# A change to a kernel

A Trainium2 kernel in Tile for eight cores. Each change is traced through the code before it is run; then its result is given, and at the end why.

## The inputs

From the reference program:

~~~python
kernel_name = 'mk_recurrent_d2_jaxref_r8_a2907b'
~~~

The reference program's inputs, by name, type and shape, before any split over the cores:

~~~text
L0_attn_inputs: bfloat16 [16, 512, 128]
L0_attn_Wq: bfloat16 [128, 128]
L0_attn_bq: bfloat16 [128]
L0_ffn_phi_w: bfloat16 [2048, 128]
L0_ffn_phi_b: bfloat16 [2048]
L0_ffn_expert_w: bfloat16 [64, 128, 128]
L0_ffn_expert_b: bfloat16 [64, 128]
L1_attn_W_in: bfloat16 [128, 128]
L1_attn_W_ig: bfloat16 [128, 128]
L1_attn_b_ig: bfloat16 [128]
L1_attn_W_rg: bfloat16 [128, 128]
L1_attn_b_rg: bfloat16 [128]
L1_attn_lam: bfloat16 [128]
L1_attn_W_out: bfloat16 [128, 128]
L1_attn_h0: bfloat16 [1, 1, 128]
L1_attn_norm_w: bfloat16 [128]
L1_ffn_W_r: bfloat16 [128, 128]
L1_ffn_W_k: bfloat16 [128, 128]
L1_ffn_W_v: bfloat16 [128, 128]
L1_ffn_mu_r: bfloat16 [128]
L1_ffn_mu_k: bfloat16 [128]
~~~

## The kernel

This version passes the check below. Parts that the changes do not touch are left out, as marked.

~~~python
import numpy as np
import ml_dtypes
from concourse import mybir, bass
from concourse.libnrt import PhysicalAddress, get_dma_mask_from_physical, logical_to_physical_core_id
AF = mybir.ActivationFunctionType
ALU = mybir.AluOpType
AX = mybir.AxisListType
F32 = mybir.dt.float32
BF = mybir.dt.bfloat16
I32 = mybir.dt.int32
ENG = mybir.EngineType
SQD = float(1.0 / np.sqrt(np.float32(128.0)))
def input_shard_spec():
    ax = ("core_a", "core_b", "hbm")
    return {
        "L0_attn_inputs": (ax, None, None),
        "L0_ffn_expert_w": (ax, None, None),
        "L0_ffn_expert_b": (ax, None),
    }
def _table():
    k = np.arange(128)
    ident = np.eye(128)
# ... lines 23 to 25 left out
    avg = np.full((128, 128), 1.0 / 128)
# ... lines 27 to 32 left out
def kernel(tc, ins, outs):
    nc = tc.nc
    V, S, G, T = nc.vector, nc.scalar, nc.gpsimd, nc.tensor
    out = outs[0]
    groups = [list(range(8))]
# ... lines 38 to 45 left out
    ):
        with tc.manual_schedule(engines={ENG.PE, ENG.DVE, ENG.Activation, ENG.Pool}):
            wrm = sb.tile([128, 256], BF, name="wrm")
            G.memset(wrm[:], 0.0)
            xt = sb.tile([128, 8, 128], BF, name="xt")
            xv = ins["L0_attn_inputs"].rearrange("b (p t) d -> p b (t d)", t=4)
            ph = sb.tile([128, 16, 128], BF, name="ph")
            phv = ins["L0_ffn_phi_w"].rearrange("(j p) d -> p j d", p=128)
            ct = sb.tile([128, 804], BF, name="ct")
# ... lines 55 to 60 left out
            pbr = sb.tile([16, 128], BF, name="pbr")
# ... lines 62 to 64 left out
            vec = sb.tile([5, 128], BF, name="vec")
            names = ("L0_attn_bq", "L1_attn_b_ig", "L1_attn_b_rg", "L1_attn_lam", "L1_attn_h0", "L1_attn_norm_w", "L1_ffn_mu_r", "L1_ffn_mu_k")
            def load_row(i, tile, row):
                src = ins[names[i]]
                src = src[0] if names[i] == "L1_attn_h0" else src[:].unsqueeze(0)
                nc.sync.dma_start(out=tile[row:row + 1, :], in_=src)
            vec3 = sb.tile([3, 128], BF, name="vec3")
            for i in range(3):
                load_row(5 + i, vec3, i)
            wst = sb.tile([128, 7, 128], BF, name="wst")
# ... lines 75 to 78 left out
            wq = sb.tile([128, 128], BF, name="wq")
            nc.sync.dma_start(out=wq[:], in_=ins["L0_attn_Wq"][:, :])
            nc.sync.dma_start(out=ct[:, 292:804], in_=table[:, 292:804])
            ew = sb.tile([128, 8, 128], BF, name="ew")
            nc.sync.dma_start(out=ew[:], in_=ins["L0_ffn_expert_w"].rearrange("n d h -> d n h"))
            eb = sb.tile([8, 128], BF, name="eb")
            nc.sync.dma_start(out=eb[:], in_=ins["L0_ffn_expert_b"][:, :])
            pbrow = sb.tile([1, 2048], BF, name="pbrow")
# ... lines 87 to 94 left out
            eps5 = sb.tile([128, 1], F32, name="eps5")
            G.memset(eps5[:], 1e-5)
            eps6 = sb.tile([128, 1], F32, name="eps6")
            G.memset(eps6[:], 1e-6)
            lnq = sb.tile([128, 1], F32, name="lnq")
            G.memset(lnq[:], float(np.log(0.25)))
            eps8 = sb.tile([128, 1], F32, name="eps8")
            G.memset(eps8[:], 1e-8)
            mhalf = sb.tile([128, 8], F32, name="mhalf")
            G.memset(mhalf[:], -0.5)
            identf = sb.tile([128, 128], F32, name="identf")
            ttm = sb.tile([128, 2, 4, 128], BF, name="ttm")
            G.memset(ttm[:], 0.0)
            VV = sb.tile([128, 8, 128], BF, name="VV")
            xTs = []
            for b in range(2):
                xT = sb.tile([128, 4, 130], BF, name=f"xT{b}")
                G.memset(xT[:, :, 0:2], 0.0)
                xTs.append(xT)
            xn = sb.tile([128, 8, 128], BF, name="xn")
            mv = sb.tile([128, 8, 2], F32, name="mv")
            rstd = sb.tile([128, 8], F32, name="rstd")
            lnv = sb.tile([128, 8], F32, name="lnv")
            xnT = sb.tile([128, 1024], BF, name="xnT")
            phB = sb.tile([128, 16, 128], BF, name="phB")
            pbT = sb.tile([128, 16], F32, name="pbT")
            st0 = sb.tile([128, 8, 6], F32, name="st0")
            pbp = sb.tile([16, 32, 4], BF, name="pbp")
            wp = pl.tile([128, 256], F32, tag="l", name="wp")
            for i in range(22):
                T.matmul(wp[:], wrm[:, 0:128], wrm[:], start=True, stop=True)
            def stats(ts):
                for t in ts:
                    V.bn_stats(st0[:, t, :], xt[:, t, :])
                for t in ts:
                    V.bn_aggr(mv[:, t, :], st0[:, t, :])
            def norm(b):
                sl = slice(4 * b, 4 * b + 4)
                S.activation(lnv[:, sl], mv[:, sl, 1], AF.Ln, bias=eps5[:])
                S.activation(rstd[:, sl], lnv[:, sl], AF.Exp, scale=-0.5)
            def xnorm(b):
                for t in (4 * b + 3, 4 * b, 4 * b + 1, 4 * b + 2):
                    eng = G if t == 7 else V
                    eng.tensor_scalar(xn[:, t, :], xt[:, t, :], mv[:, t, 0:1], rstd[:, t:t + 1], ALU.subtract, ALU.mult)
            def xturn(b):
                tp = px.tile([128, 512], BF, tag="x")
                for t in range(4):
                    T.transpose(tp[:, 128 * t:128 * t + 128], xn[:, 4 * b + t, :], ident)
                V.tensor_copy(xnT[:, 512 * b:512 * b + 512], tp[:])
            def phiturn(g, eng):
                tp = pt.tile([128, 4, 128], BF, tag="t")
                for j in range(4):
                    T.transpose(tp[:, j, :], ph[:, 4 * g + j, :], ident)
                o, i_ = phB[:, 4 * g:4 * g + 4, :].rearrange("d j (p l) -> d j l p", l=4), tp[:].rearrange("d j (l p) -> d j l p", l=4)
                if eng is S:
                    S.copy(o, i_)
                else:
                    V.tensor_copy(o, i_)
            fs = sb.tile([128, 5], F32, name="fs")
            fa = sb.tile([128, 1], F32, name="fa")
            fm = sb.tile([1, 1], F32, name="fm")
            fi = sb.tile([1, 1], I32, name="fi")
# ... lines 157 to 165 left out
            bp = pz.tile([128, 16], BF, tag="z")
# ... lines 167 to 169 left out
        EB = sb.tile([128, 16, 1024], BF, name="EB")
        XS = sb.tile([128, 8, 256], BF, name="XS")
        XR = sb.tile([128, 8, 256], BF, name="XR")
        YA = sb.tile([128, 8, 256], BF, name="YA")
        OG = [[sb.tile([128, 8, 256], BF, name=f"OG{b}{h}") for h in range(2)] for b in range(2)]
        with tc.collective(replica_groups=groups, shared_outs=[XR[:], YA[:], OG[0][0][:], OG[0][1][:], OG[1][0][:], OG[1][1][:]], sems=6) as cc:
            dds = {}
            xps_ = {}
            def logits(j, hs=(0, 1)):
                for h in hs:
                    lp = pl.tile([128, 512], F32, tag="l")
                    T.matmul(lp[:], phB[:, j, :], xnT[:, 512 * h:512 * h + 512], start=True, stop=True)
                    S.activation(EB[:, j, 512 * h:512 * h + 512], lp[:], AF.Exp, bias=pbT[:, j:j + 1])
            def turn(j):
                tp = pt.tile([128, 8, 128], BF, tag="t")
                zt = pz.tile([128, 32], F32, tag="z")
                for z in range(8):
                    T.transpose(tp[:, z, :], EB[:, j, 128 * z:128 * z + 128], ident)
                    T.matmul(zt[:, 4 * z:4 * z + 4], EB[:, j, 128 * z:128 * z + 128], zdm, start=True, stop=True)
                rd = wk.tile([128, 32], BF, tag="rd")
                with nc.allow_low_precision(reason="reciprocal of the group sum, a bf16 factor"):
                    V.reciprocal(rd[:], zt[:])
                dd = wk.tile([128, 8, 128], BF, tag="dd")
                V.tensor_tensor(dd[:].rearrange("z t (p l) -> z t p l", l=4), tp[:].rearrange("z t (p l) -> z t p l", l=4),
                                rd[:].rearrange("z (t l) -> z t l", l=4).unsqueeze(2).broadcast_to([128, 8, 32, 4]), ALU.mult)
                dds[j] = dd
            def gatherx(j):
                if j % 4 == 0:
                    xps_[0] = px.tile([128, 4, 128], F32, tag="x", name=f"xp{j}")
                dd = dds.pop(j)
                for z in range(8):
                    T.matmul(xps_[0][:, j % 4, :], xn[:, z, :], dd[:, z, :], start=(z == 0), stop=(z == 7))
                if j % 4 == 3:
                    r = j // 2 - 1
                    S.copy(XS[:, r:r + 2, :].rearrange("d r f -> d (r f)"), xps_[0][:].rearrange("d j f -> d (j f)"))
            QT = sb.tile([128, 1024], BF, name="QT")
            QN = sb.tile([128, 1024], BF, name="QN")
            vc = sb.tile([128, 9], F32, name="vc")
            def qkv(k):
                b = k // 2
                bs = slice(512 * b, 512 * b + 512)
                if k == 0:
                    vps2 = pz.tile([128, 5], BF, tag="z")
                    T.transpose(vps2[:], vec[:], ident[0:5, 0:5])
                    V.tensor_copy(vc[:, 0:5], vps2[:])
                    V.tensor_scalar(vc[:, 8:9], vps2[:, 0:1], -SQD, None, ALU.mult)
                qp = pz.tile([128, 512], F32, tag="z")
                if k % 2 == 0:
                    T.matmul(qp[:], wq[:], xnT[:, bs], start=True, stop=True)
                    S.activation(QT[:, bs], qp[:], AF.Identity, bias=vc[:, 0:1])
                    S.activation(QN[:, bs], qp[:], AF.Identity, scale=-SQD, bias=vc[:, 8:9])
                else:
                    T.matmul(qp[:], ones[0:1, :], vec[0:1, :].unsqueeze(1).broadcast_to([1, 4, 128]), start=True, stop=False, skip_group_check=True)
                    for t in range(4):
                        T.matmul(qp[:, 128 * t:128 * t + 128], xnT[:, 512 * b + 128 * t:512 * b + 128 * t + 128], wq[:], start=False, stop=(t == 3), skip_group_check=True)
                    S.copy(VV[:, 4 * b:4 * b + 4, :], qp[:].rearrange("p (t d) -> p t d", t=4))
            wT = sb.tile([128, 9, 128], BF, name="wT")
            hb = sb.tile([128, 2], F32, name="hb")
            la = sb.tile([128, 1], F32, name="la")
            c4 = sb.tile([128, 1], F32, name="c4")
            omu = sb.tile([128, 2], F32, name="omu")
            def weights():
                V.tensor_scalar(hb[:], vc[:, 1:3], 0.5, None, ALU.mult)
                V.tensor_scalar(la[:], vc[:, 3:4], -80.0, None, ALU.max)
                S.activation(la[:], la[:], AF.Exp, scale=-1.0)
                V.tensor_scalar(la[:], la[:], 1.0, None, ALU.add)
                V.reciprocal(la[:], la[:])
                S.activation(la[:], la[:], AF.Ln, bias=eps8[:])
                V.tensor_scalar(c4[:], la[:], 4.0, None, ALU.mult)
            wps_ = {}
            def weights2(k):
                if k == 0:
                    vps3 = pz.tile([128, 3], BF, tag="z")
                    T.transpose(vps3[:], vec3[:], ident[0:3, 0:3])
                    V.tensor_copy(vc[:, 5:8], vps3[:])
                    wps_[0] = px.tile([128, 8, 128], BF, tag="x", name="wps")
                    for i in range(7):
                        T.transpose(wps_[0][:, i, :], wst[:, i, :], ident)
                    V.tensor_scalar(omu[:], vc[:, 6:8], -1.0, 1.0, ALU.mult, ALU.add)
                    return
                wps = wps_[0]
                if k == 1:
                    V.tensor_scalar(wT[:, 0, :], wps[:, 0, :], 0.5, None, ALU.mult)
                    V.tensor_copy(wT[:, 1:3, :], wps[:, 1:3, :])
                    S.activation(wT[:, 4, :], wps[:, 4, :], AF.Copy, scale=vc[:, 6:7])
                    S.activation(wT[:, 5, :], wps[:, 4, :], AF.Copy, scale=omu[:, 0:1])
                else:
                    V.tensor_scalar(wT[:, 3, :], wps[:, 3, :], vc[:, 5:6], None, ALU.mult)
                    V.tensor_copy(wT[:, 8, :], wps[:, 6, :])
                    S.activation(wT[:, 6, :], wps[:, 5, :], AF.Copy, scale=vc[:, 7:8])
                    S.activation(wT[:, 7, :], wps[:, 5, :], AF.Copy, scale=omu[:, 1:2])
            pE = [sb.tile([128, 4, 512], BF, name=f"pE{b}") for b in range(2)]
            pT = [sb.tile([128, 4, 4, 128], BF, name=f"pT{b}") for b in range(2)]
            mxs = [sb.tile([128, 4], F32, name=f"mx{b}") for b in range(2)]
            rsum = [sb.tile([128, 4], F32, name=f"rsum{b}") for b in range(2)]
            sps = {}
            def eprob(b, i, pool, tag):
                sp = pool.tile([128, 512], F32, tag=tag, name=f"sp{b}{i}")
                T.matmul(sp[:], QN[:, 512 * b + 128 * i:512 * b + 128 * i + 128], QT[:, 512 * b:512 * b + 512], start=True, stop=True)
                V.tensor_reduce(mxs[b][:, i:i + 1], sp[:], AX.X, ALU.min)
                sps[b, i] = sp
            def eexp(b, i):
                S.activation(pE[b][:, i, :], sps.pop((b, i))[:], AF.Exp, scale=-1.0, bias=mxs[b][:, i:i + 1], accum_out=rsum[b][:, i:i + 1])
            def eturn(b, h, eng=V):
                tp = pt.tile([128, 2, 4, 128], BF, tag="t")
                for i in range(2):
                    for k in range(4):
                        T.transpose(tp[:, i, k, :], pE[b][:, 2 * h + i, 128 * k:128 * k + 128], ident)
                o = pT[b][:, 2 * h:2 * h + 2, :, :]
                if eng is S:
                    S.copy(o, tp[:])
                else:
                    V.tensor_copy(o, tp[:])
            def safety(q):
                if q < 4:
                    jk = wk.tile([128, 512], BF, tag="jq")
                    S.activation(jk[:], ph[:, 4 * q:4 * q + 4, :].rearrange("p j d -> p (j d)"), AF.Square, scale=4.0, accum_out=fs[:, q:q + 1])
                elif q == 4:
                    jk = wk.tile([128, 512], BF, tag="jq")
                    S.activation(jk[:, 0:16], pbT[:], AF.Square, accum_out=fs[:, 4:5])
                    V.tensor_copy(identf[:], ident)
                elif q == 5:
                    V.tensor_reduce(fa[:], fs[:], AX.X, ALU.add)
                    fp = pz.tile([1, 128], F32, tag="z")
                    T.transpose(fp[:], fa[:], identf[:])
                    V.reduce_max(fm[:], fp[:], axis=AX.X)
                    V.tensor_scalar(fi[:], fm[:], 400.0, None, ALU.is_ge)
            with tc.manual_schedule(engines={ENG.PE, ENG.DVE, ENG.Activation, ENG.Pool}):
# ... lines 298 to 302 left out
                for j in range(16):
# ... lines 304 to 315 left out
                        safety(j - 2)
                    if 8 <= j < 12:
                        qkv(j - 8)
                    if j == 13:
                        weights()
                    if j >= 12:
                        eprob(0, j - 12, px, "x")
                gatherx(15)
                eexp(0, 3)
            rv = nc.values_load(fi[:], min_val=0, max_val=1)
            with tc.If(rv):
                lg = wk.tile([128, 2048], F32, tag="lg", bufs=1)
                ls = wk.tile([128, 2048], F32, tag="ls", bufs=1)
                cb = wk.tile([128, 2048], BF, tag="cb", bufs=1)
                xs = wk.tile([128, 2048], F32, tag="xs", bufs=1)
                V.memset(xs[:], 0.0)
                full = lambda a: a[:].rearrange("z (j p l) -> z j p l", j=16, l=4)
                with tc.For_i(0, 1024, 128) as t0:
                    for q in range(4):
                        lp = pl.tile([128, 512], F32, tag="l")
                        T.matmul(lp[:], xnT[:, bass.ds(t0, 128)], phB[:, 4 * q:4 * q + 4, :], start=True, stop=False)
                        T.matmul(lp[:].rearrange("z (j p l) -> z j p l", j=4, l=4), ones[0:1, :],
                                 pbrow[:, 512 * q:512 * q + 512].rearrange("o (j l p) -> o j p l", j=4, l=4), start=False, stop=True)
                        V.tensor_copy(lg[:, 512 * q:512 * q + 512], lp[:])
                    for d in range(2):
# ... lines 341 to 348 left out
                        m = wk.tile([128, n], F32, tag=f"fm{d}", bufs=1)
# ... lines 350 to 356 left out
                        if d == 0:
                            for q in range(4):
                                xq = px.tile([128, 512], F32, tag="x")
                                T.matmul(xq[:], xn[:].rearrange("p t d -> p (t d)")[:, bass.ds(t0, 128)], cb[:, 512 * q:512 * q + 512], start=True, stop=True)
                                V.tensor_tensor(xs[:, 512 * q:512 * q + 512], xs[:, 512 * q:512 * q + 512], xq[:], ALU.add)
                        else:
                            for h in range(2):
                                tp = pt.tile([128, 8, 128], BF, tag="t")
# ... lines 365 to 368 left out
            inc = cc.remote_dma_broadcast_einops(XR[:], XS[:], remote_sem=cc.sems[0], rearrange="R p S f -> S p R f")
            cc.wait_inc(cc.sems[0], inc, acquire=[XR[:]])
            RC = sb.tile([128, 1024], BF, name="RC")
            zps = [pz.tile([128, 4, 32], F32, tag="z", name=f"zp{b}") for b in range(2)]
            def zmm(b, ts):
                for t in ts:
                    for j in range(16):
                        T.matmul(zps[b][:, t, :], EB[:, j, 512 * b + 128 * t:512 * b + 128 * t + 128], zcm, start=(j == 0), stop=(j == 15))
            rcfs = {}
            ysb = sb.tile([128, 256], BF, name="ysb")
            def combine(b):
                rcf = wk.tile([128, 128], F32, tag="rcf")
                rcfs[b] = rcf
                S.activation(rcf[:], zps[b][:].rearrange("z t p -> z (t p)"), AF.Ln)
                rcb = wk.tile([128, 4, 32], BF, tag="rcb")
                S.activation(rcb[:].rearrange("z t p -> z (t p)"), rcf[:], AF.Exp, scale=-1.0)
                return rcb
            def rcturn(b, rcb):
                rcx = wk.tile([128, 4, 32, 4], BF, tag="rcx", name=f"rcx{b}")
                V.tensor_copy(rcx[:], rcb[:].unsqueeze(3).broadcast_to([128, 4, 32, 4]))
                rp = pt.tile([128, 512], BF, tag="t")
                for t in range(4):
                    T.transpose(rp[:, 128 * t:128 * t + 128], rcx[:, t].rearrange("z p l -> z (p l)"), ident)
                V.tensor_copy(RC[:, 512 * b:512 * b + 512], rp[:])
            def cmul(b, js, eng):
                for j in js:
                    o = EB[:, j:j + 2, 512 * b:512 * b + 512]
                    eng.tensor_tensor(o, o, RC[:, 512 * b:512 * b + 512].unsqueeze(1).broadcast_to([128, 2, 512]), ALU.mult)
            sat = sb.tile([128, 8, 128], BF, name="sat")
            def attend(b, h):
                op = pt.tile([128, 2, 128], F32, tag="t")
                for g in range(2):
                    for k in range(4):
                        T.matmul(op[:, g, :], pT[b][:, 2 * h + g, k, :], VV[:, 4 * b + k, :], start=(k == 0), stop=(k == 3))
                if h == 0:
                    V.tensor_scalar(rsum[b][:], rsum[b][:], 2.0, None, ALU.mult)
                    V.reciprocal(rsum[b][:], rsum[b][:])
                for g in range(2):
                    c = 2 * h + g
                    S.activation(sat[:, 4 * b + c, :], op[:, g, :], AF.Copy, scale=rsum[b][:, c:c + 1])
            winT, wigT, wrgT, woutT, wrA, wrB, wkA, wkB, wvT = (wT[:, i, :] for i in range(9))
            def expert():
                yield
                xc = sb.tile([128, 256], BF, name="xc")
                xps = px.tile([128, 256], F32, tag="x")
                for r in range(8):
                    T.matmul(xps[:], ident, XR[:, r, :], start=(r == 0), stop=(r == 7))
                V.tensor_scalar(xc[:], xps[:], -33000.0, 65000.0, ALU.max, ALU.min)
                yield
                cps = px.tile([128, 256], F32, tag="x")
                T.matmul(cps[:], cent, xc[:], start=True, stop=True)
                xsq = sb.tile([128, 256], BF, name="xsq")
                S.activation(xsq[:], cps[:], AF.Square)
                yield
                vps = pz.tile([128, 256], F32, tag="z")
                T.matmul(vps[:], avg, xsq[:], start=True, stop=True)
                lnx = sb.tile([128, 256], F32, name="lnx")
                S.activation(lnx[:], vps[:], AF.Ln, bias=eps5[:])
                S.activation(lnx[:], lnx[:], AF.Exp, scale=-0.5)
                yield
                xh = sb.tile([128, 256], F32, name="xh")
                V.tensor_tensor(xh[:], cps[:], lnx[:], ALU.mult)
                S.activation(xh[:], xh[:], AF.Exp, scale=2.0)
                yield
                S.activation(xh[:], xh[:], AF.Ln, bias=1.0)
                S.activation(xh[:], xh[:], AF.Exp, scale=-1.0)
                for l in range(4):
                    V.tensor_scalar(ttm[:, :, l, :].rearrange("d i (p l) -> d i p l", l=4)[:, :, :, l],
                                    xh[:].rearrange("d (i p l) -> d i p l", i=2, l=4)[:, :, :, l], -2.0, 1.0, ALU.mult, ALU.add)
                yield
                yps = px.tile([128, 256], F32, tag="x")
                for i in range(2):
                    T.matmul(yps[:, 128 * i:128 * i + 128], sel[:, 128 * i:128 * i + 128], eb[:], start=(i == 0), stop=False, skip_group_check=True)
                for i in range(2):
                    for l in range(4):
                        T.matmul(yps[:, 128 * i:128 * i + 128], ttm[:, i, l, :], ew[:, 4 * i + l, :], start=False, stop=(l == 3), skip_group_check=True)
                V.tensor_copy(ysb[:], yps[:])
                inc = cc.remote_dma_broadcast_einops(YA[:], ysb[:], remote_sem=cc.sems[1], repeat="R p f -> S p R f")
                cc.wait_inc(cc.sems[1], inc, acquire=[YA[:]])
            with tc.manual_schedule(engines={ENG.PE, ENG.DVE, ENG.Activation, ENG.Pool}):
                ex = expert()
                eprob(1, 0, pl, "l")
                eprob(1, 1, pl, "l")
                zmm(0, (0, 1))
                eexp(1, 0)
                eprob(1, 2, pl, "l")
                eexp(1, 1)
                zmm(0, (2, 3))
                eprob(1, 3, pl, "l")
                eexp(1, 2)
                r0 = combine(0)
                eexp(1, 3)
                next(ex)
                next(ex)
                rcturn(0, r0)
                next(ex)
                eturn(0, 0)
                next(ex)
                cmul(0, (0,), V)
                cmul(0, (12, 14), G)
                next(ex)
                eturn(0, 1)
                zmm(1, range(4))
                cmul(0, (2,), V)
                next(ex)
                r1 = combine(1)
                tdm = sb.tile([128, 1], F32, name="tdm")
                S.activation(tdm[:], rcfs[1][:, 0:1], AF.Tanh)
                for _ in ex:
                    pass
                rcturn(1, r1)
                cmul(0, (4,), V)
                attend(0, 0)
                eturn(1, 0)
                cmul(0, (6,), V)
                cmul(1, (10, 12, 14), G)
                attend(0, 1)
                eturn(1, 1)
                cmul(0, (8, 10), V)
                attend(1, 0)
                attend(1, 1)
                cmul(1, (0, 2, 4, 6, 8), V)
            x1 = sb.tile([128, 8, 128], BF, name="x1")
            x2 = [[sb.tile([128, 256], BF, name=f"x2{b}{h}") for h in range(2)] for b in range(2)]
            mv1 = sb.tile([128, 8, 2], F32, name="mv1")
            ve1 = sb.tile([128, 8], F32, name="ve1")
            rs1 = sb.tile([128, 8], F32, name="rs1")
            st_ = [dict() for _ in range(2)]
            yps_ = {}
            xns_ = {}
            sgs_ = {}
            def ymm(b, ts):
                for t in ts:
                    if t % 2 == 0:
                        yps_[b, t // 2] = (px if b else pl).tile([128, 2, 128], F32, tag="x" if b else "l", name=f"yp{b}{t}")
                    yp = yps_[b, t // 2]
                    for j in range(16):
                        tt0 = 512 * b + 128 * t
                        T.matmul(yp[:, t % 2, :], EB[:, j, tt0:tt0 + 128], YA[:, j // 2, 128 * (j % 2):128 * (j % 2) + 128], start=(j == 0), stop=(j == 15))
            def ygate(b, h):
                yp = yps_[b, h]
                th = wk.tile([128, 2, 128], BF, tag="th")
                S.activation(th[:], yp[:], AF.Tanh, scale=0.5)
                sg = wk.tile([128, 2, 128], BF, tag="sg")
                V.scalar_tensor_tensor(sg[:], th[:], 1.0, yp[:], ALU.add, ALU.mult)
                sgs_[b, h] = sg
            def yadd(b, h):
                sl = slice(4 * b + 2 * h, 4 * b + 2 * h + 2)
                sg = sgs_.pop((b, h))
                V.tensor_tensor(sg[:], sg[:], sat[:, sl, :], ALU.mult)
                V.tensor_tensor(x1[:, sl, :], sg[:], xt[:, sl, :], ALU.add)
            def ystat(b, h):
                t0 = 4 * b + 2 * h
                sl = slice(t0, t0 + 2)
                for t in (t0, t0 + 1):
                    V.bn_stats(st0[:, t, :], x1[:, t, :])
                for t in (t0, t0 + 1):
                    V.bn_aggr(mv1[:, t, :], st0[:, t, :])
                V.tensor_scalar(ve1[:, sl], mv1[:, sl, 1], 1e-5, None, ALU.add)
                G.tensor_tensor(rs1[:, sl], ve1[:, sl], mhalf[:, sl], ALU.pow)
            def ynorm(b, h):
                xn1 = wk.tile([128, 2, 128], BF, tag="xn1", name=f"xn1{b}{h}")
                for k in range(2):
                    t = 4 * b + 2 * h + k
                    V.tensor_scalar(xn1[:, k, :], x1[:, t, :], mv1[:, t, 0:1], rs1[:, t:t + 1], ALU.subtract, ALU.mult)
                xns_[b, h] = xn1
            def yturn(b, h):
                tp = pt.tile([128, 2, 128], BF, tag="t")
                for k in range(2):
                    T.transpose(tp[:, k, :], xns_[b, h][:, k, :], ident)
                V.tensor_copy(xTs[b][:, 2 * h:2 * h + 2, 2:130], tp[:])
            nat = "p (q t) -> p t q"
            def gate_mm(b):
                xT = xTs[b]
                cur = [xT[:, t, 2:130] for t in range(4)]
                prv = [xT[:, 3, 1:129], cur[0], cur[1], cur[2]]
                gr = pl.tile([128, 512], F32, tag="l", name=f"gr{b}")
                for t in range(4):
                    T.matmul(gr[:, 128 * t:128 * t + 128], wrgT, cur[t], start=True, stop=True)
                kp = px.tile([128, 512], F32, tag="x", name=f"kp{b}")
                for t in range(4):
                    T.matmul(kp[:, 128 * t:128 * t + 128], wkA, cur[t], start=True, stop=False)
                    T.matmul(kp[:, 128 * t:128 * t + 128], wkB, prv[t], start=False, stop=True)
                gi = pt.tile([128, 512], F32, tag="t", name=f"gi{b}")
                for t in range(4):
                    T.matmul(gi[:, 128 * t:128 * t + 128], wigT, cur[t], start=True, stop=True)
                rp = pl.tile([128, 512], F32, tag="l", name=f"rp{b}")
                for t in range(4):
                    T.matmul(rp[:, 128 * t:128 * t + 128], cur[t], wrA, start=True, stop=False)
                    T.matmul(rp[:, 128 * t:128 * t + 128], prv[t], wrB, start=False, stop=True)
                gp = pz.tile([128, 512], F32, tag="z", name=f"gp{b}")
                for t in range(4):
                    T.matmul(gp[:, 128 * t:128 * t + 128], winT, cur[t], start=True, stop=True)
                st_[b].update(gr=gr, kp=kp, gi=gi, rp=rp, gp=gp)
            def new(b, n, dt=BF):
                st_[b][n] = wk.tile([128, 512], dt, tag=n, name=f"{n}{b}")
                return st_[b][n][:]
            def g_thr(b):
                S.activation(new(b, "thr", F32).rearrange(nat, t=4), st_[b]["gr"][:].rearrange("p (t q) -> p t q", t=4), AF.Tanh, scale=0.5, bias=hb[:, 1:2])
            def g_kr(b, eng):
                if eng is S:
                    S.activation(new(b, "kr"), st_[b]["kp"][:], AF.Relu)
                else:
                    V.tensor_scalar(new(b, "kr"), st_[b]["kp"][:], 0.0, None, ALU.max)
            def g_ka(b):
                kr = st_[b]["kr"][:]
                V.tensor_tensor(new(b, "ka"), kr, kr, ALU.mult)
            def g_a2(b):
                aa = st_[b]["aa"][:]
                G.tensor_tensor(new(b, "a2", F32), aa, aa, ALU.mult)
            def g_a2m(b):
                a2 = st_[b]["a2"][:]
                V.tensor_scalar(a2, a2, -1.0, 1.0, ALU.mult, ALU.add)
            def g_thi(b):
                S.activation(new(b, "thi"), st_[b]["gi"][:], AF.Tanh, scale=0.5, bias=hb[:, 0:1])
            def g_thf(b):
                S.activation(new(b, "thf"), st_[b]["rp"][:], AF.Tanh, scale=0.5)
            def g_ix(b):
                V.scalar_tensor_tensor(new(b, "ix").rearrange(nat, t=4), st_[b]["thi"][:].rearrange("p (t q) -> p t q", t=4), 1.0,
                                       st_[b]["gp"][:].rearrange("p (t q) -> p t q", t=4), ALU.add, ALU.mult)
            def g_vp(b):
                vp = pz.tile([128, 512], F32, tag="z", name=f"vp{b}")
                for t in range(4):
                    T.matmul(vp[:, 128 * t:128 * t + 128], st_[b]["ka"][:, 128 * t:128 * t + 128], wvT, start=True, stop=True)
                st_[b]["vp"] = vp
            def g_aa(b):
                S.activation(new(b, "aa", F32), st_[b]["thr"][:], AF.Exp, scale=c4[:], bias=c4[:])
            def g_ff(b):
                V.scalar_tensor_tensor(new(b, "ff"), st_[b]["thf"][:], 1.0, st_[b]["vp"][:], ALU.add, ALU.mult)
            def g_thg(b):
                S.activation(new(b, "thg"), st_[b]["ff"][:], AF.Tanh, scale=0.25)
            def g_g2(b):
                d = st_[b]
                V.scalar_tensor_tensor(new(b, "g2"), d["thg"][:], 1.0, d["ff"][:], ALU.add, ALU.mult)
            def root(b):
                d = st_[b]
                S.activation(d["a2"][:], d["a2"][:], AF.Ln, bias=eps6[:])
                S.activation(new(b, "uu"), d["a2"][:], AF.Exp, scale=0.5)
            def scan(b):
                d = st_[b]
                V.tensor_tensor(d["ix"][:], d["ix"][:], d["uu"][:], ALU.mult)
                V.tensor_tensor_scan(new(b, "hh"), d["aa"][:], d["ix"][:], vc[:, 4:5], ALU.mult, ALU.add)
            def recur(b):
                d = st_[b]
                hh = d["hh"]
                if b == 0:
                    S.activation(new(b, "hsq"), hh[:], AF.Square)
                hsq = d["hsq"]
                vs = pz.tile([128, 4], F32, tag="z", name=f"vs{b}")
                sp = px.tile([128, 512], F32, tag="x", name=f"so{b}")
                for t in range(4):
                    T.matmul(sp[:, 128 * t:128 * t + 128], hh[:, t:512:4], woutT, start=True, stop=True)
                for t in range(4):
                    T.matmul(vs[:, t:t + 1], hsq[:, t:512:4], avg[:, 0:1], start=True, stop=True)
                rl = wk.tile([128, 4], F32, tag="rl")
                S.activation(rl[:], vs[:], AF.Ln, bias=eps6[:])
                rr = wk.tile([128, 4], F32, tag="rr", name=f"rr{b}")
                S.activation(rr[:], rl[:], AF.Exp, scale=-0.5, bias=lnq[:])
                d.update(sp=sp, rr=rr)
            def finish(b, h):
                d = st_[b]
                g2, sp, rr = d["g2"], d["sp"], d["rr"]
                c = slice(256 * h, 256 * h + 256)
                for t in (2 * h, 2 * h + 1):
                    ct_ = slice(128 * t, 128 * t + 128)
                    if b == 0:
                        S.activation(d["hsq"][:, ct_], sp[:, ct_], AF.Copy, scale=rr[:, t:t + 1])
                    else:
                        V.scalar_tensor_tensor(g2[:, ct_], sp[:, ct_], rr[:, t:t + 1], g2[:, ct_], ALU.mult, ALU.mult)
                if b == 0:
                    V.tensor_tensor(g2[:, c], g2[:, c], d["hsq"][:, c], ALU.mult)
                V.tensor_tensor(x2[b][h][:], g2[:, c], x1[:, 4 * b + 2 * h:4 * b + 2 * h + 2, :].rearrange("p t d -> p (t d)"), ALU.add)
            def gather(b, h):
                og, x2h, sem = OG[b][h], x2[b][h], cc.sems[2 + 2 * b + h]
                for arm in tc.SwitchCoreId([ENG.Pool, ENG.SP], n=256):
                    me = arm.logical % 8
                    base = (arm.logical - me) % 128
                    phys = [logical_to_physical_core_id(base + r, arm.node_id_4, trn_type="TRN2") for r in range(8)]
                    if me:
                        pa = PhysicalAddress.from_phys(phys[0], node_id=arm.node_id_4)
                        cc.remote_dma(og[:, me, :], x2h[:], remote_sem=sem, pid=pa.pnc, routing_id=pa.rid,
                                      dma_engine_mask=get_dma_mask_from_physical(phys[me], phys[0]))
                    else:
                        tot = sum(get_dma_mask_from_physical(phys[r], phys[0]).bit_count() for r in range(1, 8))
                        ov = out.rearrange("(r b) (p t) d -> b p r (t d)", b=2, t=4)[b]
                        c = slice(256 * h, 256 * h + 256)
                        nc.sync.dma_start(out=ov[:, 0, c], in_=x2h[:])
                        cc.wait_inc(sem, tot, acquire=[og[:]])
                        nc.sync.dma_start(out=ov[:, 1:8, c], in_=og[:, 1:8, :])
            with tc.manual_schedule(engines={ENG.PE, ENG.DVE, ENG.Activation, ENG.Pool}):
                ymm(0, (0, 1))
                ygate(0, 0)
                yadd(0, 0)
                ystat(0, 0)
                ymm(0, (2, 3))
                ygate(0, 1)
                yadd(0, 1)
                ystat(0, 1)
                ynorm(0, 0)
                ymm(1, (0, 1, 2))
                ygate(1, 0)
                yturn(0, 0)
                ynorm(0, 1)
                ymm(1, (3,))
                yadd(1, 0)
                yturn(0, 1)
                ystat(1, 0)
                ygate(1, 1)
                gate_mm(0)
                yadd(1, 1)
                ystat(1, 1)
                ynorm(1, 0)
                yturn(1, 0)
                g_thr(0)
                g_aa(0)
                g_a2(0)
                g_kr(0, S)
                ynorm(1, 1)
                yturn(1, 1)
                gate_mm(1)
                g_ka(0)
                g_vp(0)
                g_thi(0)
                g_thf(0)
                g_ix(0)
                g_ff(0)
                g_thr(1)
                g_aa(1)
                g_a2(1)
                g_kr(1, V)
                g_ka(1)
                g_vp(1)
                g_a2m(0)
                g_thg(0)
                g_thf(1)
                g_ff(1)
                g_thi(1)
                g_ix(1)
                g_g2(0)
                g_a2m(1)
                g_thg(1)
                g_g2(1)
                S.preload_act_table_set("natural_log_exp_and_others")
                root(0)
                scan(0)
                root(1)
                scan(1)
                recur(0)
                d1 = st_[1]
                V.tensor_tensor(new(1, "hsq"), d1["hh"][:], d1["hh"][:], ALU.mult)
                finish(0, 0)
                finish(0, 1)
                recur(1)
                finish(1, 0)
                finish(1, 1)
            for b in range(2):
                for h in range(2):
                    gather(b, h)
~~~

## The check

Each version is built for the chip and then run in the instruction-level simulator with its race detector on. The run must end, and the outputs must be finite and agree with the reference within bounds. A version can fail by a data race, a semaphore race, a deadlock, NaN or inf, wrong values, a read of memory that it has not written, or a refusal by the build. The simulator fills memory that was never written with NaN and refuses most reads of bytes that still belong to an earlier tile. Tile gives a tile its slot at its first write; tiles of one tag take their slots in the order in which the code first writes them, while other ready work may be reordered; a deadlock over slots is found when the kernel is built. The race detector takes semaphore waits and drains, with what follows from them, as order. Queue order serves between TensorE's matmuls and transposes, except in the row-tile case below; on another engine it does not order a compute instruction's write after an earlier compute instruction's read, whatever the distance. It also counts as data races, when nothing orders them, two engines on one PSUM bank and 32-partition quadrant, reads included; two matmuls from different row tiles of one tiling mode into one bank and quadrant; and two Pool instructions in which different Q7 cores both read or both write the same 16 partitions, the cores being counted from each operand's start partition. A wait on an engine's compute instruction covers its earlier compute instructions. Most reads of SBUF or PSUM bytes last written under another tensor's name are refused, padding included.

## Change 1, to the kernel above

~~~diff
--- before.py
+++ after.py
@@ -171,8 +171,8 @@
         XS = sb.tile([128, 8, 256], BF, name="XS")
         XR = sb.tile([128, 8, 256], BF, name="XR")
         YA = sb.tile([128, 8, 256], BF, name="YA")
-        OG = [[sb.tile([128, 8, 256], BF, name=f"OG{b}{h}") for h in range(2)] for b in range(2)]
-        with tc.collective(replica_groups=groups, shared_outs=[XR[:], YA[:], OG[0][0][:], OG[0][1][:], OG[1][0][:], OG[1][1][:]], sems=6) as cc:
+        OG = [[sb.tile([128, 8, 512], BF, name="OG00")], [sb.tile([128, 8, 256], BF, name=f"OG1{h}") for h in range(2)]]
+        with tc.collective(replica_groups=groups, shared_outs=[XR[:], YA[:], OG[0][0][:], OG[1][0][:], OG[1][1][:]], sems=5) as cc:
             dds = {}
             xps_ = {}
             def logits(j, hs=(0, 1)):
@@ -228,14 +228,17 @@
             la = sb.tile([128, 1], F32, name="la")
             c4 = sb.tile([128, 1], F32, name="c4")
             omu = sb.tile([128, 2], F32, name="omu")
-            def weights():
-                V.tensor_scalar(hb[:], vc[:, 1:3], 0.5, None, ALU.mult)
-                V.tensor_scalar(la[:], vc[:, 3:4], -80.0, None, ALU.max)
-                S.activation(la[:], la[:], AF.Exp, scale=-1.0)
-                V.tensor_scalar(la[:], la[:], 1.0, None, ALU.add)
-                V.reciprocal(la[:], la[:])
-                S.activation(la[:], la[:], AF.Ln, bias=eps8[:])
-                V.tensor_scalar(c4[:], la[:], 4.0, None, ALU.mult)
+            def weights(k):
+                if k == 0:
+                    V.tensor_scalar(hb[:], vc[:, 1:3], 0.5, None, ALU.mult)
+                    V.tensor_scalar(la[:], vc[:, 3:4], -80.0, None, ALU.max)
+                    S.activation(la[:], la[:], AF.Exp, scale=-1.0)
+                elif k == 1:
+                    V.tensor_scalar(la[:], la[:], 1.0, None, ALU.add)
+                    V.reciprocal(la[:], la[:])
+                    S.activation(la[:], la[:], AF.Ln, bias=eps8[:])
+                else:
+                    V.tensor_scalar(c4[:], la[:], 4.0, None, ALU.mult)
             wps_ = {}
             def weights2(k):
                 if k == 0:
@@ -316,10 +319,10 @@
                         safety(j - 2)
                     if 8 <= j < 12:
                         qkv(j - 8)
-                    if j == 13:
-                        weights()
+                    if 9 <= j < 12:
+                        weights(j - 9)
                     if j >= 12:
-                        eprob(0, j - 12, px, "x")
+                        eprob(0, j - 12, *((px, "x") if j < 14 else (pl, "l")))
                 gatherx(15)
                 eexp(0, 3)
             rv = nc.values_load(fi[:], min_val=0, max_val=1)
@@ -395,14 +398,18 @@
                     o = EB[:, j:j + 2, 512 * b:512 * b + 512]
                     eng.tensor_tensor(o, o, RC[:, 512 * b:512 * b + 512].unsqueeze(1).broadcast_to([128, 2, 512]), ALU.mult)
             sat = sb.tile([128, 8, 128], BF, name="sat")
+            ops_ = {}
+            def rsumr(b):
+                V.tensor_scalar(rsum[b][:], rsum[b][:], 2.0, None, ALU.mult)
+                V.reciprocal(rsum[b][:], rsum[b][:])
             def attend(b, h):
                 op = pt.tile([128, 2, 128], F32, tag="t")
                 for g in range(2):
                     for k in range(4):
                         T.matmul(op[:, g, :], pT[b][:, 2 * h + g, k, :], VV[:, 4 * b + k, :], start=(k == 0), stop=(k == 3))
-                if h == 0:
-                    V.tensor_scalar(rsum[b][:], rsum[b][:], 2.0, None, ALU.mult)
-                    V.reciprocal(rsum[b][:], rsum[b][:])
+                ops_[b, h] = op
+            def sates(b, h):
+                op = ops_.pop((b, h))
                 for g in range(2):
                     c = 2 * h + g
                     S.activation(sat[:, 4 * b + c, :], op[:, g, :], AF.Copy, scale=rsum[b][:, c:c + 1])
@@ -447,8 +454,8 @@
                 cc.wait_inc(cc.sems[1], inc, acquire=[YA[:]])
             with tc.manual_schedule(engines={ENG.PE, ENG.DVE, ENG.Activation, ENG.Pool}):
                 ex = expert()
-                eprob(1, 0, pl, "l")
-                eprob(1, 1, pl, "l")
+                eprob(1, 0, px, "x")
+                eprob(1, 1, px, "x")
                 zmm(0, (0, 1))
                 eexp(1, 0)
                 eprob(1, 2, pl, "l")
@@ -460,36 +467,38 @@
                 eexp(1, 3)
                 next(ex)
                 next(ex)
+                rsumr(0)
+                next(ex)
+                next(ex)
                 rcturn(0, r0)
+                eturn(0, 0)
+                cmul(0, (12, 14, 10), G)
+                eturn(0, 1)
+                cmul(0, (0,), V)
                 next(ex)
-                eturn(0, 0)
-                next(ex)
-                cmul(0, (0,), V)
-                cmul(0, (12, 14), G)
-                next(ex)
-                eturn(0, 1)
                 zmm(1, range(4))
                 cmul(0, (2,), V)
                 next(ex)
+                cmul(0, (4,), V)
+                attend(0, 0)
+                rsumr(1)
+                attend(0, 1)
                 r1 = combine(1)
-                tdm = sb.tile([128, 1], F32, name="tdm")
-                S.activation(tdm[:], rcfs[1][:, 0:1], AF.Tanh)
+                sates(0, 0)
+                sates(0, 1)
                 for _ in ex:
                     pass
                 rcturn(1, r1)
-                cmul(0, (4,), V)
-                attend(0, 0)
-                eturn(1, 0)
                 cmul(0, (6,), V)
-                cmul(1, (10, 12, 14), G)
-                attend(0, 1)
-                eturn(1, 1)
-                cmul(0, (8, 10), V)
-                attend(1, 0)
-                attend(1, 1)
+                eturn(1, 0, S)
+                cmul(0, (8,), V)
+                cmul(1, (12, 14), G)
+                eturn(1, 1, S)
+                tdm = sb.tile([128, 1], F32, name="tdm")
+                S.activation(tdm[:], rcfs[1][:, 0:1], AF.Tanh)
                 cmul(1, (0, 2, 4, 6, 8), V)
             x1 = sb.tile([128, 8, 128], BF, name="x1")
-            x2 = [[sb.tile([128, 256], BF, name=f"x2{b}{h}") for h in range(2)] for b in range(2)]
+            x2 = [sb.tile([128, 512], BF, name=f"x2{b}") for b in range(2)]
             mv1 = sb.tile([128, 8, 2], F32, name="mv1")
             ve1 = sb.tile([128, 8], F32, name="ve1")
             rs1 = sb.tile([128, 8], F32, name="rs1")
@@ -610,56 +619,65 @@
                 V.tensor_tensor_scan(new(b, "hh"), d["aa"][:], d["ix"][:], vc[:, 4:5], ALU.mult, ALU.add)
             def recur(b):
                 d = st_[b]
-                hh = d["hh"]
-                if b == 0:
-                    S.activation(new(b, "hsq"), hh[:], AF.Square)
-                hsq = d["hsq"]
-                vs = pz.tile([128, 4], F32, tag="z", name=f"vs{b}")
+                hh, hsq = d["hh"], d["hsq"]
+                vs = pt.tile([128, 4], F32, tag="t", name=f"vs{b}")
+                for t in range(4):
+                    T.matmul(vs[:, t:t + 1], hsq[:, t:512:4], avg[:, 0:1], start=True, stop=True)
                 sp = px.tile([128, 512], F32, tag="x", name=f"so{b}")
                 for t in range(4):
                     T.matmul(sp[:, 128 * t:128 * t + 128], hh[:, t:512:4], woutT, start=True, stop=True)
-                for t in range(4):
-                    T.matmul(vs[:, t:t + 1], hsq[:, t:512:4], avg[:, 0:1], start=True, stop=True)
                 rl = wk.tile([128, 4], F32, tag="rl")
-                S.activation(rl[:], vs[:], AF.Ln, bias=eps6[:])
                 rr = wk.tile([128, 4], F32, tag="rr", name=f"rr{b}")
-                S.activation(rr[:], rl[:], AF.Exp, scale=-0.5, bias=lnq[:])
+                if b:
+                    S.activation(rl[:], vs[:], AF.Ln, bias=eps6[:])
+                    S.activation(rr[:], rl[:], AF.Exp, scale=-0.5, bias=lnq[:])
+                else:
+                    V.tensor_scalar(rl[:], vs[:], 16.0, 16e-6, ALU.mult, ALU.add)
+                    G.tensor_tensor(rr[:], rl[:], mhalf[:, 0:4], ALU.pow)
                 d.update(sp=sp, rr=rr)
             def finish(b, h):
                 d = st_[b]
                 g2, sp, rr = d["g2"], d["sp"], d["rr"]
                 c = slice(256 * h, 256 * h + 256)
                 for t in (2 * h, 2 * h + 1):
-                    ct_ = slice(128 * t, 128 * t + 128)
-                    if b == 0:
-                        S.activation(d["hsq"][:, ct_], sp[:, ct_], AF.Copy, scale=rr[:, t:t + 1])
+                    k = slice(128 * t, 128 * t + 128)
+                    if b and h:
+                        S.activation(d["hsq"][:, k], sp[:, k], AF.Copy, scale=rr[:, t:t + 1])
                     else:
-                        V.scalar_tensor_tensor(g2[:, ct_], sp[:, ct_], rr[:, t:t + 1], g2[:, ct_], ALU.mult, ALU.mult)
-                if b == 0:
+                        V.scalar_tensor_tensor(g2[:, k], sp[:, k], rr[:, t:t + 1], g2[:, k], ALU.mult, ALU.mult)
+                if b and h:
                     V.tensor_tensor(g2[:, c], g2[:, c], d["hsq"][:, c], ALU.mult)
-                V.tensor_tensor(x2[b][h][:], g2[:, c], x1[:, 4 * b + 2 * h:4 * b + 2 * h + 2, :].rearrange("p t d -> p (t d)"), ALU.add)
-            def gather(b, h):
-                og, x2h, sem = OG[b][h], x2[b][h], cc.sems[2 + 2 * b + h]
+                V.tensor_tensor(x2[b][:, c], g2[:, c], x1[:, 4 * b + 2 * h:4 * b + 2 * h + 2, :].rearrange("p t d -> p (t d)"), ALU.add)
+            def gather(b, hs):
+                w = 512 // len(hs)
+                sems = [cc.sems[2 + b + h] for h in hs]
                 for arm in tc.SwitchCoreId([ENG.Pool, ENG.SP], n=256):
                     me = arm.logical % 8
                     base = (arm.logical - me) % 128
                     phys = [logical_to_physical_core_id(base + r, arm.node_id_4, trn_type="TRN2") for r in range(8)]
                     if me:
                         pa = PhysicalAddress.from_phys(phys[0], node_id=arm.node_id_4)
-                        cc.remote_dma(og[:, me, :], x2h[:], remote_sem=sem, pid=pa.pnc, routing_id=pa.rid,
-                                      dma_engine_mask=get_dma_mask_from_physical(phys[me], phys[0]))
+                        for h in hs:
+                            cc.remote_dma(OG[b][h][:, me, :], x2[b][:, w * h:w * h + w], remote_sem=sems[h], pid=pa.pnc, routing_id=pa.rid,
+                                          dma_engine_mask=get_dma_mask_from_physical(phys[me], phys[0]))
                     else:
                         tot = sum(get_dma_mask_from_physical(phys[r], phys[0]).bit_count() for r in range(1, 8))
                         ov = out.rearrange("(r b) (p t) d -> b p r (t d)", b=2, t=4)[b]
-                        c = slice(256 * h, 256 * h + 256)
-                        nc.sync.dma_start(out=ov[:, 0, c], in_=x2h[:])
-                        cc.wait_inc(sem, tot, acquire=[og[:]])
-                        nc.sync.dma_start(out=ov[:, 1:8, c], in_=og[:, 1:8, :])
+                        for h in hs:
+                            nc.sync.dma_start(out=ov[:, 0, w * h:w * h + w], in_=x2[b][:, w * h:w * h + w])
+                        for h in hs:
+                            cc.wait_inc(sems[h], tot, acquire=[OG[b][h][:]])
+                            nc.sync.dma_start(out=ov[:, 1:8, w * h:w * h + w], in_=OG[b][h][:, 1:8, :])
             with tc.manual_schedule(engines={ENG.PE, ENG.DVE, ENG.Activation, ENG.Pool}):
                 ymm(0, (0, 1))
+                attend(1, 0)
+                attend(1, 1)
                 ygate(0, 0)
+                sates(1, 0)
+                sates(1, 1)
                 yadd(0, 0)
                 ystat(0, 0)
+                cmul(1, (10,), V)
                 ymm(0, (2, 3))
                 ygate(0, 1)
                 yadd(0, 1)
@@ -670,57 +688,59 @@
                 yturn(0, 0)
                 ynorm(0, 1)
                 ymm(1, (3,))
+                yturn(0, 1)
                 yadd(1, 0)
-                yturn(0, 1)
-                ystat(1, 0)
                 ygate(1, 1)
                 gate_mm(0)
+                ystat(1, 0)
+                g_thr(0)
+                g_kr(0, S)
+                g_aa(0)
+                g_a2(0)
+                g_ka(0)
+                g_vp(0)
+                g_thf(0)
+                g_thi(0)
                 yadd(1, 1)
+                g_ff(0)
+                g_a2m(0)
+                g_thg(0)
                 ystat(1, 1)
+                g_ix(0)
                 ynorm(1, 0)
                 yturn(1, 0)
-                g_thr(0)
-                g_aa(0)
-                g_a2(0)
-                g_kr(0, S)
                 ynorm(1, 1)
                 yturn(1, 1)
                 gate_mm(1)
-                g_ka(0)
-                g_vp(0)
-                g_thi(0)
-                g_thf(0)
-                g_ix(0)
-                g_ff(0)
-                g_thr(1)
-                g_aa(1)
-                g_a2(1)
+                S.preload_act_table_set("natural_log_exp_and_others")
+                root(0)
+                scan(0)
+                g_g2(0)
                 g_kr(1, V)
                 g_ka(1)
                 g_vp(1)
-                g_a2m(0)
-                g_thg(0)
+                d0 = st_[0]
+                V.tensor_tensor(new(0, "hsq"), d0["hh"][:], d0["hh"][:], ALU.mult)
+                recur(0)
+                S.activation(tdm[:], d0["uu"][:, 511:512], AF.Tanh)
+                g_thr(1)
                 g_thf(1)
+                g_aa(1)
+                g_a2(1)
+                g_thi(1)
                 g_ff(1)
-                g_thi(1)
+                g_thg(1)
+                finish(0, 0)
+                finish(0, 1)
                 g_ix(1)
-                g_g2(0)
                 g_a2m(1)
-                g_thg(1)
                 g_g2(1)
                 S.preload_act_table_set("natural_log_exp_and_others")
-                root(0)
-                scan(0)
                 root(1)
                 scan(1)
-                recur(0)
-                d1 = st_[1]
-                V.tensor_tensor(new(1, "hsq"), d1["hh"][:], d1["hh"][:], ALU.mult)
-                finish(0, 0)
-                finish(0, 1)
+                V.tensor_tensor(new(1, "hsq"), st_[1]["hh"][:], st_[1]["hh"][:], ALU.mult)
                 recur(1)
                 finish(1, 0)
                 finish(1, 1)
-            for b in range(2):
-                for h in range(2):
-                    gather(b, h)
+            gather(0, (0,))
+            gather(1, (0, 1))
~~~

### Trace

1. The hunks in order.
   - OG: `OG00` becomes one `[128, 8, 512]` tile, with two `OG1{h}` tiles and `sems=5`.
   - `weights(k)` is split over j = 9, 10, 11; `eprob(0, 2)` and `eprob(0, 3)` move from tag "x" to tag "l".
   - `attend` is split into `attend`, `rsumr` and `sates`, passing `ops_`.
   - The expert section moves `eprob(1, 0..1)` to tag "x" and reorders `next(ex)`, `rcturn`, `eturn`, `cmul` and `tdm`.
   - `x2` becomes one `[128, 512]` tile per b.
   - `recur`: `vs` moves from tag "z" to "t"; for b = 0, `rr` comes from Pool pow.
   - `finish` uses ACT only for b = 1, h = 1.
   - `gather(b, hs)` is rewritten, and the last section is reordered.

2. Do the semaphore and buffer indices agree? `gather(0, (0,))` gives w = 512, `sems` = [cc.sems[2]], source `x2[0][:, 0:512]`, destination `OG[0][0][:, me, :]`, 512 wide. `gather(1, (0, 1))` gives w = 256, cc.sems[3] and cc.sems[4], halves 0:256 and 256:512, and destinations `OG[1][0]` and `OG[1][1]`. The highest index is 4, so `sems=5` suffices. No semaphore is shared, and `tot` still sums the masks of seven senders, one DMA each. Core 0 writes its own rows, then waits on each semaphore with `acquire` before reading that OG. All five shared tiles are listed. Bytes: 8 KiB per partition replaces 4 + 4, and `x2` is equal too. Core 0's waits depend only on senders that wait for nothing in this block.

3. Does `weights(k)` read written bytes? `qkv(0)` at j = 8 fills `vc[:, 0:5]`. At j = 9, `hb` and `la` are computed; j = 10 adds 1, takes the reciprocal and Ln; j = 11 writes `c4`. The formula is unchanged, and `vc[:, 5:8]` is not used.

4. Can the slot tags deadlock at j = 14 and 15? `eprob(0, 2)` and `eprob(0, 3)` now share "l" with `logits`. The release is `eexp(0, i)`; `eexp(0, 3)` is printed after the loop, the others are among omitted lines. `turn(j)` needs `EB[:, j]` complete, so the logits lead the turns. A cycle needs a logits write placed after a score whose `eexp` is issued later than that logits' Exp on ACT; no printed line shows this. The question remains as a small residue.

5. Are the generator steps right? `expert` has six yields. After the change, `next` runs twice (to the XR sum), twice more (centring, variance), once (xh Exp), once (ttm), then the `for` finishes: six in all, as before. On "x": sp10, sp11, xps, cps, yps. The first two are released by `eexp(1, 0)` and `eexp(1, 1)` before xps matters. On "z", zp0 is read by `combine(0)` before `zmm(1)` needs its slot, while vps is read by ACT.

6. Does holding `op` block PE? `attend(0, 0)` and `attend(0, 1)` take "t" tiles, read by `sates` after `combine(1)` on ACT. `combine(1)` needs `zmm(1)`, earlier on PE. `rsumr(0)` precedes on DVE and follows every `eexp(0, i)`. So ACT progresses and the tiles return before `rcturn(1)` needs one. The b = 1 pair behaves alike: `ygate(0, 0)` needs only `ymm(0, (0, 1))`, issued before `attend(1, *)`. `sates(1, *)` follows `rsumr(1)` and precedes `yadd(1, *)`.

7. Is every EB block multiplied exactly once before use? For b = 0: Pool 12, 14, 10 and DVE 0, 2, 4, 6, 8. For b = 1: Pool 12, 14; DVE 0 to 8, then `cmul(1, (10,), V)` in the next section. Each step covers j:j+2, so all 16 are covered. `ymm(0, ...)` reads only columns 0:512, and `ymm(1, (0, 1, 2))` comes after the last multiply. `zmm(1)` precedes every b = 1 multiply. Covered.

8. Do the gate-section slots cycle? On "z": gp0, vp0, gp1, vp1; gp1 and vp1 need the slots that `g_ff(0)` and `g_ix(0)` release, both issued before. On "l": gr1 follows `g_thr(0)` and rp1 follows `g_thf(0)`. On "x": kp1 follows `ygate(1, 1)`; so0 follows `g_kr(0, S)`. On "t": vs0 may wait for `g_thi(1)` in the worst case, with only one slot. ACT reaches it through `root(0)`, `tdm`, `g_thr(1)`, `g_thf(1)` and `g_aa(1)`, none of which needs `recur(0)`. No cycle closes.

9. Do the per-batch wk tags overlap badly? `g_a2m(0)` precedes `root(0)`, `g_g2(0)` precedes `finish(0, *)`, and `g_ix(0)` precedes `scan(0)`. The new `hsq` of b = 0 is written by DVE before `recur(0)` reads it; that of b = 1 before `recur(1)`. `tdm` is first written from `rcfs[1]`, later from `uu` column 511, which `root(0)` fills. No reader precedes a writer.

10. Is the Pool pow legal and equal? `rl` = 16·vs + 16e-6 on DVE from PSUM into SBUF; Pool raises it to −0.5 with `mhalf[:, 0:4]`. This is 0.25·(vs + 1e-6)^−0.5, the same as Exp of −0.5·Ln plus ln 0.25. The Trainium skill's PSUM page forbids Pool in PSUM; both Pool inputs are SBUF.

11. Does `finish(1, *)` put two engines in one bank? DVE reads sp t = 0, 1 and ACT reads t = 2, 3, different columns of one bank, and the same skill page says even reads collide there. However, both are accesses to one PSUM tile, and Tile serialises same-bank accesses by two engines within one tensor; it orders them. ACT's write into `hsq` columns 256:512 comes after the vs matmuls, a tracked write after read. `g2` is then multiplied by the scaled half, the same product as before.

12. Operands of the S-engine `eturn`: bf16 PSUM to bf16 SBUF copy, legal, and the shapes `[128, 2, 4, 128]` match.

13. Weighing: indices, counts, formulas and slot lifetimes agree. The riskiest new access is the pair of sp readers in `finish(1, 0)` and `finish(1, 1)`, closed by Tile's same-bank serialisation of the tile written by `T.matmul(sp[:, 128 * t:128 * t + 128], ...)`. The remaining doubt is the unseen order of `logits` and `eexp` in step 4. The forecast is a pass.

Verdict before the run: it passes the check (chance of passing: 83 in 100).

### Result

The version passed the check.

## Why change 1 passed

A near version deadlocked:

~~~text
concourse.bass_interp.DeadlockException: Deadlock detected!
Tile vs0_1727 (needed by I-1728, InstMatmult from kernel.py::625) is waiting for a slot of tag 'z' of pool 'pz' (bufs=2); all of that tag's slots are held by gp1_1702, vp1_1720.
If the tiles on a line above must be live at the same time, raise bufs= for their tag or give some of them another tag.
Core 0, ins I-1729, InstMatmult from kernel.py::625 deadlocked waiting for instruction I-1728, InstMatmult from kernel.py::625 to start in instruction I-1729
Core 0, ins I-1730, InstMatmult from kernel.py::625 deadlocked waiting for instruction I-1729, InstMatmult from kernel.py::625 to start in instruction I-1730
[cut]
~~~

From that version to this one:

~~~diff
--- before.py
+++ after.py
@@ -621,5 +621,5 @@
                 d = st_[b]
                 hh, hsq = d["hh"], d["hsq"]
-                vs = pz.tile([128, 4], F32, tag="z", name=f"vs{b}")
+                vs = pt.tile([128, 4], F32, tag="t", name=f"vs{b}")
                 for t in range(4):
                     T.matmul(vs[:, t:t + 1], hsq[:, t:512:4], avg[:, 0:1], start=True, stop=True)
~~~

The tightest place is `recur(0)`, which the change moves ahead of `g_ff(1)` and `g_ix(1)`. The line that keeps it right is `vs = pt.tile([128, 4], F32, tag="t", name=f"vs{b}")`.

The near version wrote `pz.tile(..., tag="z")`. Its message says that `vs0` waits for a slot of tag 'z' (bufs=2), with both slots held by `gp1` and `vp1`. These are read by `g_ix(1)` and `g_ff(1)`. Both are DVE instructions issued after `V.tensor_scalar(rl[:], vs[:], 16.0, 16e-6, ...)`, which needs `vs0`. PE waits for a slot, DVE waits for PE, and the slots wait for DVE, so the cycle closes. The message prints the holders; the DVE link is read from the code.

In the kernel before the change, `recur(0)` came after those two readers, so tag "z" was safe there.

With tag "t", the last earlier tile is `gi1`. Its reader `g_thi(1)` is on ACT, where nothing ahead of it reads `vs0`. The rule, from the code and message: a tile must not wait for slots whose last readers all stand behind its own reader on an engine whose order `manual_schedule` fixes.

On a chip. No chip run of this version is shown, and a pass in the simulator leaves that open.

The trace in hindsight. The forecast was right, and step 8 decided it: with even one "t" slot, ACT reaches `g_thi(1)` through `root(0)`, `tdm`, `g_thr(1)`, `g_thf(1)` and `g_aa(1)`. It did not say why "z" would fail.

Step 2 is false in "then waits on each semaphore": `cc.wait_inc` by default only declares the count, and the later DMA reading `OG[b][h]` waits.

Recounted and sound: six `next` calls in step 5, sixteen blocks per batch in step 7, the 0.25 factor in step 10.

Step 4 rested on left-out lines; the pass settles its doubt for the build and simulator. Step 13 put the main risk on the `sp` readers; the near run shows the slot of `vs0` as the tighter place.

To carry over. When a reordering moves the reader of a PSUM tile ahead of other readers on an engine whose order `manual_schedule` fixes, list the holders of that tile's tag at its first write and check that not all of the tag's slots are held by tiles released only behind that reader.
